# A change to a kernel

A Trainium2 kernel in Tile for eight cores. Each change is traced through the code before it is run; then its result is given, and at the end why.

## The inputs

From the reference program:

~~~python
kernel_name = 'mk_seq_preln_d1_jaxref_r8_760494'
~~~

The reference program's inputs, by name, type and shape, before any split over the cores:

~~~text
L0_attn_x: bfloat16 [1, 2048, 256]
L0_attn_W_qkv: bfloat16 [2048, 256]
L0_attn_W_z: bfloat16 [1024, 256]
L0_attn_W_b: bfloat16 [16, 256]
L0_attn_W_a: bfloat16 [16, 256]
L0_attn_W_out: bfloat16 [256, 1024]
L0_attn_conv_w: bfloat16 [2048, 1, 4]
L0_attn_dt_bias: bfloat16 [16]
L0_attn_A_log: bfloat16 [16]
L0_attn_norm_weight: bfloat16 [64]
L0_ffn_norm_w: bfloat16 [256]
L0_ffn_router_w: bfloat16 [32, 256]
L0_ffn_w1: bfloat16 [32, 256, 256]
L0_ffn_w2: bfloat16 [32, 128, 256]
L0_ffn_sg: bfloat16 [256, 256]
L0_ffn_su: bfloat16 [256, 256]
L0_ffn_sd: bfloat16 [256, 256]
~~~

## The kernel

This version passes the check below.

~~~python
import ml_dtypes
import numpy as np
import concourse.bass as bass
import concourse.tile as tile
from concourse import mybir
from concourse.kernels.custom_comms.mesh import (
    tile_mesh_allgather_device,
    tile_mesh_alltoall_device,
)
F32 = mybir.dt.float32
BF16 = mybir.dt.bfloat16
U16 = mybir.dt.uint16
ACTF = mybir.ActivationFunctionType
ALU = mybir.AluOpType
AX = mybir.AxisListType
GROUP = [list(range(8))]
ALL8 = ("core_a", "core_b", "hbm")
NT = 16
NB = 4
NE = 32
def input_shard_spec():
    return {
        "L0_attn_W_z": (ALL8, None),
        "L0_attn_W_b": (ALL8, None),
        "L0_attn_W_a": (ALL8, None),
        "L0_attn_dt_bias": (ALL8,),
        "L0_attn_A_log": (ALL8,),
    }
def _host_consts():
    i = np.arange(128)
    r = i % 64
    t = np.arange(64)
    same = (i[:, None] // 64) == (i[None, :] // 64)
    ident = np.eye(128, dtype=np.float32)
    idc = (r[:, None] == t[None, :]).astype(np.float32)
    neg = np.where(r[:, None] > t[None, :], -30000.0, 0.0).astype(np.float32)
    tri = (r[:, None] <= t[None, :]).astype(np.float32)
    tribd = (same & (i[:, None] <= i[None, :])).astype(np.float32)
    onesbd = same.astype(np.float32)
    cb = np.concatenate([ident, idc, neg], axis=1).astype(ml_dtypes.bfloat16)
    cf = np.concatenate([ident, onesbd, tribd, tri], axis=1).astype(np.float32)
    ms = []
    for k in range(6):
        s = 1 << k
        m = (
            (r[:, None] // (2 * s) == t[None, :] // (2 * s))
            & (r[:, None] % (2 * s) >= s)
            & (t[None, :] % (2 * s) < s)
        )
        ms.append(m.astype(np.uint16))
    return cb, cf, np.concatenate(ms, axis=1)
def bc(ap, shape):
    return ap.to_broadcast(shape)
def kernel(tc: tile.TileContext, ins: dict, outs: list, dbg=None) -> None:
    nc = tc.nc
    V, S, G, T = nc.vector, nc.scalar, nc.gpsimd, nc.tensor
    x = ins["L0_attn_x"]
    out = outs[0]
    cb_np, cf_np, mk_np = _host_consts()
    cb_d = nc.inline_tensor(cb_np, name="cb_const")
    cf_d = nc.inline_tensor(cf_np, name="cf_const")
    mk_d = nc.inline_tensor(mk_np, name="mk_const")
    with (
        tc.tile_pool(name="const", bufs=1) as cp,
        tc.tile_pool(name="work", bufs=2) as wp,
        tc.tile_pool(name="psw", bufs=6, space=bass.MemoryType.PSUM) as psw,
        tc.tile_pool(name="psc", bufs=2, space=bass.MemoryType.PSUM) as psc,
    ):
        def pw(shape, dt=F32):
            return psw.tile(shape, dt, tag="w", name="w")
        mh = cp.tile([128, 1], F32, name="mh")
        V.memset(mh[:], -0.5)
        def rsqrt(dst, src, eps):
            G.tensor_scalar(dst, src, eps, None, ALU.add)
            G.tensor_tensor(dst, dst, bc(mh[:], list(dst.shape)), ALU.pow)
        xs = cp.tile([128, NT, 256], BF16, name="xs")
        xv = x[0].rearrange("(j p) d -> p j d", p=128)
        for q in range(4):
            nc.sync.dma_start(out=xs[:, 4 * q : 4 * q + 4, :], in_=xv[:, 4 * q : 4 * q + 4, :])
        cb = cp.tile([128, 256], BF16, name="cb")
        nc.scalar.dma_start(out=cb[:], in_=cb_d[:, :])
        cf = cp.tile([128, 448], F32, name="cf")
        nc.scalar.dma_start(out=cf[:], in_=cf_d[:, :])
        mk = cp.tile([128, 6, 64], U16, name="mk")
        nc.scalar.dma_start(out=mk[:].rearrange("p a b -> p (a b)"), in_=mk_d[:, :])
        identb, idc, neg = cb[:, 0:128], cb[:, 128:192], cb[:, 192:256]
        identf, onesbd, tribd, tri = cf[:, 0:128], cf[:, 128:256], cf[:, 256:384], cf[:, 384:448]
        pid = nc.sync.partition_id()
        Wqkv, cw = ins["L0_attn_W_qkv"], ins["L0_attn_conv_w"]
        wqk = cp.tile([128, 256], BF16, name="wqk")
        wv = cp.tile([128, 256], BF16, name="wv")
        cwq = cp.tile([128, 4], BF16, name="cwq")
        cwv = cp.tile([128, 4], BF16, name="cwv")
        nc.sync.dma_start(out=wqk[0:64, :], in_=Wqkv[bass.ds(pid * 64, 64), :])
        nc.sync.dma_start(out=wqk[64:128, :], in_=Wqkv[bass.ds(pid * 64 + 512, 64), :])
        nc.sync.dma_start(out=wv[:], in_=Wqkv[bass.ds(pid * 128 + 1024, 128), :])
        nc.sync.dma_start(out=cwq[0:64, :], in_=cw[bass.ds(pid * 64, 64), 0, :])
        nc.sync.dma_start(out=cwq[64:128, :], in_=cw[bass.ds(pid * 64 + 512, 64), 0, :])
        nc.sync.dma_start(out=cwv[:], in_=cw[bass.ds(pid * 128 + 1024, 128), 0, :])
        wz = cp.tile([128, 256], BF16, name="wz")
        nc.scalar.dma_start(out=wz[:], in_=ins["L0_attn_W_z"][:, :])
        wba = cp.tile([4, 256], BF16, name="wba")
        nc.scalar.dma_start(out=wba[0:2, :], in_=ins["L0_attn_W_b"][:, :])
        nc.scalar.dma_start(out=wba[2:4, :], in_=ins["L0_attn_W_a"][:, :])
        dtA = cp.tile([128, 2, 2], BF16, name="dtA")
        nc.scalar.dma_start(out=dtA[:, 0, :], in_=ins["L0_attn_dt_bias"][:].partition_broadcast(128))
        nc.scalar.dma_start(out=dtA[:, 1, :], in_=ins["L0_attn_A_log"][:].partition_broadcast(128))
        xown = cp.tile([128, 2, 256], BF16, name="xown")
        for j in range(2):
            nc.sync.dma_start(out=xown[:, j, :], in_=x[0, bass.ds(pid * 128 + 1024 * j, 128), :])
        wo_n = cp.tile([128, 2, 1024], BF16, name="wo_n")
        nc.gpsimd.dma_start(out=wo_n[:], in_=ins["L0_attn_W_out"].rearrange("(a p) c -> p a c", p=128))
        nrm = cp.tile([128, 1], BF16, name="nrm")
        for h in range(2):
            nc.gpsimd.dma_start(out=nrm[64 * h : 64 * h + 64, :], in_=ins["L0_attn_norm_weight"][:].unsqueeze(1))
        fnw = cp.tile([128, 2], BF16, name="fnw")
        nc.gpsimd.dma_start(out=fnw[:], in_=ins["L0_ffn_norm_w"][:].rearrange("(k p) -> p k", p=128))
        rw = cp.tile([32, 256], BF16, name="rw")
        nc.gpsimd.dma_start(out=rw[:], in_=ins["L0_ffn_router_w"][:, :])
        w1 = cp.tile([128, NE + 2, 2, 256], BF16, name="w1")
        w2 = cp.tile([128, NE + 2, 256], BF16, name="w2")
        w1v = ins["L0_ffn_w1"].rearrange("e (k p) f -> p e k f", p=128)
        w2v = ins["L0_ffn_w2"].rearrange("e p f -> p e f")
        for q in range(8):
            for k in range(2):
                nc.gpsimd.dma_start(out=w1[:, 4 * q : 4 * q + 4, k, :], in_=w1v[:, 4 * q : 4 * q + 4, k, :])
            nc.gpsimd.dma_start(out=w2[:, 4 * q : 4 * q + 4, :], in_=w2v[:, 4 * q : 4 * q + 4, :])
        for i, nm in enumerate(("L0_ffn_sg", "L0_ffn_su")):
            v = ins[nm].rearrange("(k p) (e f) -> p e k f", p=128, e=2)
            for e in range(2):
                nc.gpsimd.dma_start(out=w1[:, NE + e, :, 128 * i : 128 * i + 128], in_=v[:, e, :, :])
        nc.gpsimd.dma_start(out=w2[:, NE : NE + 2, :], in_=ins["L0_ffn_sd"].rearrange("(e p) f -> p e f", p=128))
        cwf = cp.tile([128, 2, 4], F32, name="cwf")
        V.tensor_copy(cwf[:, 0, :], cwq[:])
        V.tensor_copy(cwf[:, 1, :], cwv[:])
        wsc = cp.tile([128, 2, 4, 256], BF16, name="wsc")
        for i, w in enumerate((wqk, wv)):
            for tap in range(4):
                V.tensor_scalar(wsc[:, i, tap, :], w[:], cwf[:, i, tap : tap + 1], None, ALU.mult)
        WT = cp.tile([128, 2, 4, 256], BF16, name="WT")
        for tap in range(4):
            ps = pw([128, 2, 2, 128], BF16)
            for i in range(2):
                for k in range(2):
                    T.transpose(ps[:, k, i, :], wsc[:, i, tap, 128 * k : 128 * k + 128], identb)
            S.copy(WT[:, :, tap, :], ps[:].rearrange("p k i c -> p k (i c)"))
        ZT = cp.tile([128, 2, 132], BF16, name="ZT")
        ps = pw([128, 2, 132], BF16)
        for k in range(2):
            T.transpose(ps[:, k, 0:128], wz[:, 128 * k : 128 * k + 128], identb)
            T.transpose(ps[:, k, 128:132], wba[:, 128 * k : 128 * k + 128], identb[0:4, 0:4])
        S.copy(ZT[:], ps[:])
        st = cp.tile([128, NT, 6], F32, name="st")
        mv = cp.tile([128, NT, 2], F32, name="mv")
        rs = cp.tile([128, NT], F32, name="rs")
        xn = cp.tile([128, NT, 256], BF16, name="xn")
        xT = cp.tile([128, 2, 2056], BF16, name="xT")
        V.memset(xT[:, :, 0:3], 0.0)
        for q in range(4):
            sl = slice(4 * q, 4 * q + 4)
            for j in range(4 * q, 4 * q + 4):
                V.bn_stats(st[:, j, :], xs[:, j, :])
                V.bn_aggr(mv[:, j, :], st[:, j, :])
            rsqrt(rs[:, sl], mv[:, sl, 1], 1e-5)
            for j in range(4 * q, 4 * q + 4):
                eng = G if j % 2 else V
                eng.tensor_scalar(xn[:, j, :], xs[:, j, :], mv[:, j, 0:1], rs[:, j : j + 1], ALU.subtract, ALU.mult)
            ps = pw([128, 2, 4, 128], BF16)
            for j in range(4):
                for k in range(2):
                    T.transpose(ps[:, k, j, :], xn[:, 4 * q + j, 128 * k : 128 * k + 128], identb)
            S.copy(xT[:, :, 3 + 512 * q : 3 + 512 * q + 512], ps[:].rearrange("p k j t -> p k (j t)"))
        ps = pw([128, NT, 4])
        for j in range(NT):
            for k in range(2):
                T.matmul(ps[:, j, :], lhsT=xT[:, k, 3 + 128 * j : 131 + 128 * j], rhs=ZT[:, k, 128:132],
                         start=(k == 0), stop=(k == 1))
        y4 = cp.tile([128, NT, 4], F32, name="y4")
        V.tensor_copy(y4[:, :, 0:2], ps[:, :, 0:2])
        V.tensor_tensor(y4[:, :, 2:4], ps[:, :, 2:4], bc(dtA[:, 0:1, :], [128, NT, 2]), ALU.add)
        ab = cp.tile([128, NT, 4], F32, name="ab")
        V.scalar_tensor_tensor(ab[:], y4[:], -1.0, y4[:], ALU.mult, ALU.min)
        nA = cp.tile([128, 1, 2], F32, name="nA")
        S.activation(nA[:, 0, :], dtA[:, 1, :], ACTF.Exp)
        S.activation(ab[:], ab[:], ACTF.Exp)
        S.activation(ab[:], ab[:], ACTF.Ln, bias=1.0)
        gg = cp.tile([128, NT, 2], F32, name="gg")
        lb = cp.tile([128, NT, 2], F32, name="lb")
        V.scalar_tensor_tensor(gg[:], y4[:, :, 2:4], 0.0, ab[:, :, 2:4], ALU.max, ALU.add)
        V.scalar_tensor_tensor(gg[:], gg[:], -1.0, bc(nA[:], [128, NT, 2]), ALU.mult, ALU.mult)
        V.scalar_tensor_tensor(lb[:], y4[:, :, 0:2], 0.0, ab[:, :, 0:2], ALU.min, ALU.subtract)
        ps = pw([128, 2, 32])
        ggf = gg[:].rearrange("p a b -> p (a b)")
        T.matmul(ps[:, 0, :], lhsT=tribd, rhs=ggf, start=True, stop=True)
        T.matmul(ps[:, 1, :], lhsT=onesbd, rhs=ggf, start=True, stop=True)
        cc = cp.tile([128, 32], F32, name="cc")
        ex = cp.tile([128, 3, 32], F32, name="ex")
        V.tensor_tensor(cc[:], lb[:].rearrange("p a b -> p (a b)"), ps[:, 0, :], ALU.subtract)
        V.tensor_copy(ex[:, 0:2, :], ps[:])
        V.tensor_tensor(ex[:, 2, :], ex[:, 1, :], cc[:], ALU.add)
        ee = cp.tile([128, 4, 32], F32, name="ee")
        S.activation(ee[:, 0:3, :], ex[:], ACTF.Exp)
        V.tensor_scalar(ee[:, 3, :], ee[:, 0, :], -1.0, None, ALU.mult)
        eG, eGC, eKB, eGn = ee[:, 0, :], ee[:, 1, :], ee[:, 2, :], ee[:, 3, :]
        YI = [[cp.tile([128, 8, 64], BF16, name=f"yi{k}_{b}") for k in range(6)] for b in range(2)]
        for b in range(2):
            for k in range(6):
                G.tensor_copy(YI[b][k][:], bc(idc.unsqueeze(1), [128, 8, 64]))
        Sst = cp.tile([128, NT + 1, 2, 64], BF16, name="Sst")
        V.memset(Sst[0:64, 0, :, :], 0.0)
        yTs = [cp.tile([128, 8, 128], BF16, name=f"yTs{j}") for j in range(2)]
        yR = [cp.tile([128, 8, 128], BF16, name=f"yR{j}") for j in range(2)]
        def tmm(ps, lhsT, rhs, **kw):
            for u in range(8):
                for c in range(2):
                    h = slice(64 * c, 64 * c + 64)
                    T.matmul(ps[h, u, :], lhsT=lhsT(h, u), rhs=rhs(h, u), start=True, stop=True)
        for b in range(NB):
            tok = 512 * b
            us = slice(8 * b, 8 * b + 8)
            par = b % 2
            sqk = wp.tile([128, 4, 2, 64], BF16, name="sqk")
            VK = wp.tile([128, 4, 2, 128], BF16, name="VK")
            KM = wp.tile([128, 4, 2, 128], BF16, name="KM")
            for hf in range(2):
                ps = pw([128, 2, 256])
                for pp in range(2):
                    n = 0
                    for tap in range(4):
                        for k in range(2):
                            c0 = tok + 128 * (2 * hf + pp) + tap
                            T.matmul(ps[:, pp, :], lhsT=xT[:, k, c0 : c0 + 128], rhs=WT[:, k, tap, :],
                                     start=(n == 0), stop=(n == 7))
                            n += 1
                th = wp.tile([128, 2, 256], BF16, name="th")
                S.activation(th[:], ps[:], ACTF.Tanh, scale=0.5)
                V.scalar_tensor_tensor(sqk[:, 2 * hf : 2 * hf + 2].rearrange("p a b c -> p a (b c)"),
                                       th[:, :, 0:128], 1.0, ps[:, :, 0:128], ALU.add, ALU.mult)
                V.scalar_tensor_tensor(VK[:, 2 * hf : 2 * hf + 2, :, 0:64],
                                       th[:, :, 128:256].rearrange("p a (b c) -> p a b c", b=2), 1.0,
                                       ps[:, :, 128:256].rearrange("p a (b c) -> p a b c", b=2), ALU.add, ALU.mult)
            ps = pw([128, 4, 128])
            for p in range(4):
                for k in range(2):
                    c0 = tok + 128 * p + 3
                    T.matmul(ps[:, p, :], lhsT=xT[:, k, c0 : c0 + 128], rhs=ZT[:, k, 0:128],
                             start=(k == 0), stop=(k == 1))
            thz = wp.tile([128, 4, 128], BF16, name="thz")
            zs = wp.tile([128, 8, 64], BF16, name="zs")
            S.activation(thz[:], ps[:], ACTF.Tanh, scale=0.5)
            V.scalar_tensor_tensor(zs[:].rearrange("p a b -> p (a b)"), thz[:].rearrange("p a b -> p (a b)"), 1.0,
                                   ps[:].rearrange("p a b -> p (a b)"), ALU.add, ALU.mult)
            sq = wp.tile([128, 8, 64], F32, name="sq", tag="sq")
            sv = sqk[:].rearrange("p a b c -> p (a b) c")
            G.tensor_tensor(sq[:], sv, sv, ALU.mult)
            ss = wp.tile([128, 8], F32, name="ss")
            V.tensor_reduce(ss[:], sq[:], AX.X, ALU.add)
            rn = wp.tile([128, 8], F32, name="rn")
            rsqrt(rn[:], ss[:], 4e-6)
            kq = wp.tile([128, 4, 2, 64], BF16, name="kq")
            V.tensor_tensor(kq[:].rearrange("p a b c -> p (a b) c"), sv, bc(rn[:].unsqueeze(2), [128, 8, 64]), ALU.mult)
            ps = pw([64, 4, 2, 2, 64], BF16)
            for p in range(4):
                T.transpose(ps[:, p, :, 0, :], kq[:, p, 1, :], identb)
                T.transpose(ps[:, p, :, 1, :], kq[:, p, 0, :], identb)
            kqT = wp.tile([64, 4, 2, 2, 64], BF16, name="kqT")
            S.copy(kqT[:], ps[:])
            trg = wp.tile([128, 8, 64], F32, name="trg")
            G.tensor_tensor(trg[:], bc(tri.unsqueeze(1), [128, 8, 64]), bc(ggf[:, us].unsqueeze(2), [128, 8, 64]), ALU.mult)
            ps = pw([128, 8, 64])
            T.matmul(ps[:], lhsT=onesbd, rhs=trg[:], start=True, stop=False)
            T.matmul(ps[:], lhsT=identf, rhs=bc(cc[:, us].unsqueeze(2), [128, 8, 64]), start=False, stop=False)
            T.matmul(ps[:], lhsT=identb, rhs=bc(neg.unsqueeze(1), [128, 8, 64]), start=False, stop=True)
            D = wp.tile([128, 4, 2, 64], BF16, name="D")
            S.activation(D[:].rearrange("p a b c -> p (a b) c"), ps[:], ACTF.Exp)
            kk = pw([128, 4, 2, 64])
            for p in range(4):
                for c in range(2):
                    T.matmul(kk[64 * c : 64 * c + 64, p, :, :], lhsT=kqT[:, p, c, 0, :], rhs=kqT[:, p, c, :, :],
                             start=True, stop=True)
            LT = wp.tile([128, 4, 2, 64], BF16, name="LT")
            for h in range(2):
                V.scalar_tensor_tensor(LT[:, :, h, :], kk[:, :, 0, :], -1.0, D[:, :, h, :], ALU.mult, ALU.mult)
                V.tensor_tensor(KM[:, :, h, 64:128], kk[:, :, 1, :], D[:, :, h, :], ALU.mult)
            GI = wp.tile([128, 8, 64], BF16, name="GI")
            DG = wp.tile([128, 8, 64], BF16, name="DG")
            idb = bc(idc.unsqueeze(1), [128, 8, 64])
            G.tensor_tensor(GI[:], idb, bc(eGC[:, us].unsqueeze(2), [128, 8, 64]), ALU.mult)
            G.tensor_tensor(DG[:], idb, bc(eG[:, us].unsqueeze(2), [128, 8, 64]), ALU.mult)
            e4n = eGn[:, us].rearrange("p (a h) -> p a h", h=2)
            e4k = eKB[:, us].rearrange("p (a h) -> p a h", h=2)
            for h in range(2):
                G.tensor_tensor(VK[:, :, h, 64:128], kq[:, :, 1, :], bc(e4n[:, :, h : h + 1], [128, 4, 64]), ALU.mult)
                G.tensor_tensor(KM[:, :, h, 0:64], kq[:, :, 1, :], bc(e4k[:, :, h : h + 1], [128, 4, 64]), ALU.mult)
            LTu = LT[:].rearrange("p a b c -> p (a b) c")
            VKu = VK[:].rearrange("p a b c -> p (a b) c")
            KMu = KM[:].rearrange("p a b c -> p (a b) c")
            X = XT = None
            for lv in range(6):
                yi = YI[par][lv]
                ps = pw([128, 8, 64])
                tmm(ps, lambda h, u: LTu[h, u, :], (lambda h, u: idc[h, :]) if X is None else (lambda h, u: X[h, u, :]))
                V.copy_predicated(yi[:], bc(mk[:, lv : lv + 1, :], [128, 8, 64]), ps[:])
                ps = pw([128, 8, 64])
                tmm(ps, lambda h, u: yi[h, u, :], (lambda h, u: idc[h, :]) if XT is None else (lambda h, u: XT[h, u, :]))
                XTn = wp.tile([128, 8, 64], BF16, name="XT")
                S.copy(XTn[:], ps[:])
                if lv == 0:
                    X = yi
                elif lv < 5:
                    ps = pw([128, 8, 64])
                    tmm(ps, lambda h, u: XT[h, u, :], lambda h, u: yi[h, u, :])
                    Xn = wp.tile([128, 8, 64], BF16, name="X")
                    (V.tensor_copy if lv % 2 else S.copy)(Xn[:], ps[:])
                    X = Xn
                XT = XTn
            UW = wp.tile([128, 8, 128], BF16, name="UW")
            AT = wp.tile([128, 8, 64], BF16, name="AT")
            QW = wp.tile([128, 8, 64], BF16, name="QW")
            for g in range(2):
                ps = pw([128, 4, 128])
                for u in range(4):
                    for c in range(2):
                        h = slice(64 * c, 64 * c + 64)
                        T.matmul(ps[h, u, :], lhsT=XT[h, 4 * g + u, :], rhs=VKu[h, 4 * g + u, :], start=True, stop=True)
                (V.tensor_copy if g else S.copy)(UW[:, 4 * g : 4 * g + 4, :], ps[:])
            for g in range(2):
                ps = pw([128, 4, 128])
                gs = slice(4 * g, 4 * g + 4)
                for u in range(4):
                    U = 4 * g + u
                    for c in range(2):
                        h = slice(64 * c, 64 * c + 64)
                        T.matmul(ps[h, u, :], lhsT=UW[h, U, 64:128], rhs=KMu[h, U, :], start=True, stop=False, skip_group_check=True)
                        T.matmul(ps[h, u, 64:128], lhsT=kq[h, U // 2, 0, :], rhs=DG[h, U, :], start=False, stop=True, skip_group_check=True)
                V.tensor_tensor(AT[:, gs, :], ps[:, :, 0:64], GI[:, gs, :], ALU.add)
                S.copy(QW[:, gs, :], ps[:, :, 64:128])
            for p in range(4):
                for c in range(2):
                    a = slice(64 * c, 64 * c + 64)
                    o = slice(64 - 64 * c, 128 - 64 * c)
                    cps = psc.tile([128, 2, 64], F32, tag="c", name="c")
                    for h in range(2):
                        T.matmul(cps[o, h, :], lhsT=KMu[a, 2 * p + h, 0:64], rhs=UW[a, 2 * p + h, 0:64],
                                 start=(h == 0), stop=False, skip_group_check=True)
                    for h in range(2):
                        T.matmul(cps[o, h, :], lhsT=AT[a, 2 * p + h, :], rhs=Sst[a, 4 * b + p, h, :],
                                 start=False, stop=(h == 1), skip_group_check=True)
                    V.tensor_copy(Sst[o, 4 * b + p + c, :, :], cps[o, :, :])
            ps = pw([128, 8, 64])
            for u in range(8):
                for c in range(2):
                    h = slice(64 * c, 64 * c + 64)
                    T.matmul(ps[h, u, :], lhsT=KMu[h, u, 64:128], rhs=UW[h, u, 0:64], start=True, stop=False)
                    T.matmul(ps[h, u, :], lhsT=QW[h, u, :], rhs=Sst[h, 4 * b + u // 2, u % 2, :], start=False, stop=True)
            so = wp.tile([128, 8, 64], F32, name="so", tag="sq")
            S.activation(so[:], ps[:], ACTF.Square)
            sr = wp.tile([128, 8], F32, name="sr")
            V.tensor_reduce(sr[:], so[:], AX.X, ALU.add)
            rr = wp.tile([128, 8], F32, name="rr")
            rsqrt(rr[:], sr[:], 0.016384)
            zr = wp.tile([128, 8, 64], BF16, name="zr")
            G.tensor_tensor(zr[:], zs[:], bc(rr[:].unsqueeze(2), [128, 8, 64]), ALU.mult)
            yy = wp.tile([128, 4, 128], BF16, name="yy")
            V.tensor_tensor(yy[:].rearrange("p a (b c) -> p (a b) c", b=2), ps[:], zr[:], ALU.mult)
            ps = pw([128, 4, 128], BF16)
            for p in range(4):
                T.transpose(ps[:, p, :], yy[:, p, :], identb)
            S.copy(yTs[b // 2][:, 4 * (b % 2) : 4 * (b % 2) + 4, :], ps[:])
            if dbg is not None and b == 0:
                for nm, t in (("ee", ee), ("D", D), ("LT", LT), ("XT", XT), ("UW", UW), ("AT", AT), ("QW", QW), ("yy", yy), ("kq", kq), ("VK", VK), ("Sst", Sst[:, 0:4])):
                    dbg(nm, t)
            if b % 2 == 1:
                tile_mesh_alltoall_device(tc, yR[b // 2][:], yTs[b // 2][:], replica_groups=GROUP)
        nrf = cp.tile([128, 1], F32, name="nrf")
        V.tensor_scalar(nrf[:], nrm[:], 4.0, None, ALU.mult)
        fnf = cp.tile([128, 2], F32, name="fnf")
        V.tensor_copy(fnf[:], fnw[:])
        WO = cp.tile([128, 8, 256], BF16, name="WO")
        for q in range(2):
            ps = pw([128, 4, 2, 128], BF16)
            for c in range(4):
                for a in range(2):
                    T.transpose(ps[:, c, a, :], wo_n[:, a, 128 * (4 * q + c) : 128 * (4 * q + c) + 128], identb)
            S.activation(WO[:, 4 * q : 4 * q + 4, :], ps[:].rearrange("p c a o -> p c (a o)"), ACTF.Copy, scale=nrf[:, 0:1])
        RT = cp.tile([128, 2, 32], BF16, name="RT")
        ps = pw([128, 2, 32], BF16)
        for k in range(2):
            T.transpose(ps[:, k, :], rw[:, 128 * k : 128 * k + 128], identb[0:32, 0:32])
        S.copy(RT[:], ps[:])
        hT = cp.tile([128, 2, 256], BF16, name="hT")
        wT = cp.tile([32, 256], BF16, name="wT")
        base = cp.tile([128, 2, 256], F32, name="base")
        for j in range(2):
            ps = pw([128, 256])
            for s in range(8):
                T.matmul(ps[:], lhsT=yR[j][:, s, :], rhs=WO[:, s, :], start=(s == 0), stop=(s == 7))
            x1 = wp.tile([128, 256], F32, name="x1")
            V.tensor_tensor(x1[:], ps[:], xown[:, j, :], ALU.add)
            s6 = wp.tile([128, 6], F32, name="s6")
            m2 = wp.tile([128, 2], F32, name="m2")
            V.bn_stats(s6[:], x1[:])
            V.bn_aggr(m2[:], s6[:])
            r1 = wp.tile([128, 4], F32, name="r1")
            rsqrt(r1[:, 0:1], m2[:, 1:2], 1e-5)
            V.tensor_scalar(r1[:, 1:2], r1[:, 0:1], r1[:, 0:1], m2[:, 1:2], ALU.mult, ALU.mult)
            rsqrt(r1[:, 2:3], r1[:, 1:2], 1e-6)
            h0 = wp.tile([128, 256], F32, name="h0")
            V.tensor_scalar(h0[:], x1[:], m2[:, 0:1], r1[:, 0:1], ALU.subtract, ALU.mult)
            G.tensor_tensor(base[:, j, :], x1[:], h0[:], ALU.add)
            fl = wp.tile([128, 256], BF16, name="fl")
            V.tensor_scalar(fl[:], h0[:], r1[:, 2:3], None, ALU.mult)
            ps = pw([128, 2, 128], BF16)
            for k in range(2):
                T.transpose(ps[:, k, :], fl[:, 128 * k : 128 * k + 128], identb)
            for k in range(2):
                V.tensor_scalar(hT[:, k, 128 * j : 128 * j + 128], ps[:, k, :], fnf[:, k : k + 1], None, ALU.mult)
            ps = pw([128, 32])
            for k in range(2):
                T.matmul(ps[:], lhsT=hT[:, k, 128 * j : 128 * j + 128], rhs=RT[:, k, :], start=(k == 0), stop=(k == 1))
            lg = wp.tile([128, 32], F32, name="lg")
            V.tensor_copy(lg[:], ps[:])
            m8 = wp.tile([128, 8], F32, name="m8")
            V.max(m8[:], lg[:])
            nm = wp.tile([128, 1], F32, name="nm")
            V.tensor_scalar(nm[:], m8[:, 0:1], -1.0, None, ALU.mult)
            er = wp.tile([128, 32], F32, name="er")
            S.activation(er[:], lg[:], ACTF.Exp, bias=nm[:, 0:1])
            em = wp.tile([128, 32], F32, name="em")
            V.scalar_tensor_tensor(em[:], lg[:], m8[:, 3:4], er[:], ALU.is_ge, ALU.mult)
            sm = wp.tile([128, 1], F32, name="sm")
            V.tensor_reduce(sm[:], em[:], AX.X, ALU.add)
            V.reciprocal(sm[:], sm[:])
            wt = wp.tile([128, 32], BF16, name="wt")
            V.tensor_scalar(wt[:], em[:], sm[:, 0:1], None, ALU.mult)
            ps = pw([32, 128], BF16)
            T.transpose(ps[:], wt[:], identb)
            V.tensor_copy(wT[:, 128 * j : 128 * j + 128], ps[:])
            if dbg is not None:
                dbg(f"x1_{j}", x1)
                dbg(f"wt_{j}", wt)
        acc = psc.tile([128, 2, 256], F32, tag="c", name="acc")
        NG = (NE + 2) // 2
        for g in range(NG):
            gp = pw([128, 2, 256])
            up = pw([128, 2, 256])
            for e in range(2):
                for k in range(2):
                    T.matmul(gp[:, e, :], lhsT=w1[:, 2 * g + e, k, 0:128], rhs=hT[:, k, :], start=(k == 0), stop=(k == 1))
                for k in range(2):
                    T.matmul(up[:, e, :], lhsT=w1[:, 2 * g + e, k, 128:256], rhs=hT[:, k, :], start=(k == 0), stop=(k == 1))
            sg = wp.tile([128, 2, 256], BF16, name="sg")
            S.activation(sg[:], gp[:], ACTF.Silu)
            ac = wp.tile([128, 2, 256], BF16, name="ac")
            if g < NE // 2:
                wbp = pw([128, 2, 256])
                for e in range(2):
                    T.matmul(wbp[:, e, :], lhsT=bc(identb[0:32, 2 * g + e : 2 * g + e + 1], [32, 128]), rhs=wT[:], start=True, stop=True)
                wb = wp.tile([128, 2, 256], BF16, name="wb")
                S.copy(wb[:], wbp[:])
                us_ = wp.tile([128, 2, 256], BF16, name="us_")
                V.tensor_tensor(us_[:], up[:], sg[:], ALU.mult)
                V.tensor_tensor(ac[:], us_[:], wb[:], ALU.mult)
            else:
                V.tensor_tensor(ac[:], up[:], sg[:], ALU.mult)
            for e in range(2):
                for j in range(2):
                    T.matmul(acc[:, j, :], lhsT=ac[:, e, 128 * j : 128 * j + 128], rhs=w2[:, 2 * g + e, :],
                             start=(g == 0 and e == 0 and j == 0), stop=(g == NG - 1 and e == 1), skip_group_check=True)
        fo = cp.tile([128, 2, 256], BF16, name="fo")
        V.tensor_tensor(fo[:], acc[:], base[:], ALU.add)
        ev = cp.tile([128, 8, 512], BF16, name="ev")
        tile_mesh_allgather_device(tc, ev[:], fo[:].rearrange("p a b -> p (a b)"), "R p f -> S p R f", replica_groups=GROUP)
        for j in range(2):
            nc.sync.dma_start(out=out[0, 1024 * j : 1024 * j + 1024, :].rearrange("(r p) d -> p r d", p=128),
                              in_=ev[:, :, 256 * j : 256 * j + 256])
~~~

## The check

Each version is built for the chip and then run in the instruction-level simulator with its race detector on. The run must end, and the outputs must be finite and agree with the reference within bounds. A version can fail by a data race, a semaphore race, a deadlock, NaN or inf, wrong values, a read of memory that it has not written, or a refusal by the build. The simulator fills memory that was never written with NaN and refuses most reads of bytes that still belong to an earlier tile. Tile gives a tile its slot at its first write; tiles of one tag take their slots in the order in which the code first writes them, while other ready work may be reordered; a deadlock over slots is found when the kernel is built.

## Change 1, to the kernel above

~~~diff
--- before.py
+++ after.py
@@ -63,77 +63,85 @@
     with (
         tc.tile_pool(name="const", bufs=1) as cp,
         tc.tile_pool(name="work", bufs=2) as wp,
-        tc.tile_pool(name="psw", bufs=6, space=bass.MemoryType.PSUM) as psw,
-        tc.tile_pool(name="psc", bufs=2, space=bass.MemoryType.PSUM) as psc,
+        tc.tile_pool(name="keep", bufs=4) as kp,
+        tc.tile_pool(name="psp", bufs=2, space=bass.MemoryType.PSUM) as psp,
+        tc.tile_pool(name="pss", bufs=3, space=bass.MemoryType.PSUM) as pss,
+        tc.tile_pool(name="pso", bufs=1, space=bass.MemoryType.PSUM) as pso,
+        tc.tile_pool(name="psc", bufs=1, space=bass.MemoryType.PSUM) as psc,
+        tc.tile_pool(name="psa", bufs=1, space=bass.MemoryType.PSUM) as psa,
     ):
         def pw(shape, dt=F32):
-            return psw.tile(shape, dt, tag="w", name="w")
+            return psp.tile(shape, dt, tag="p", name="p")
+        def pS(shape, dt=F32):
+            return pss.tile(shape, dt, tag="s", name="s")
+        def pO(shape, dt=F32):
+            return pso.tile(shape, dt, tag="o", name="o")
         mh = cp.tile([128, 1], F32, name="mh")
         V.memset(mh[:], -0.5)
         def rsqrt(dst, src, eps):
             G.tensor_scalar(dst, src, eps, None, ALU.add)
             G.tensor_tensor(dst, dst, bc(mh[:], list(dst.shape)), ALU.pow)
-        xs = cp.tile([128, NT, 256], BF16, name="xs")
+        xs = cp.tile([128, NT, 256], BF16, name="xs", tag="big8")
         xv = x[0].rearrange("(j p) d -> p j d", p=128)
         for q in range(4):
             nc.sync.dma_start(out=xs[:, 4 * q : 4 * q + 4, :], in_=xv[:, 4 * q : 4 * q + 4, :])
-        cb = cp.tile([128, 256], BF16, name="cb")
-        nc.scalar.dma_start(out=cb[:], in_=cb_d[:, :])
-        cf = cp.tile([128, 448], F32, name="cf")
-        nc.scalar.dma_start(out=cf[:], in_=cf_d[:, :])
-        mk = cp.tile([128, 6, 64], U16, name="mk")
-        nc.scalar.dma_start(out=mk[:].rearrange("p a b -> p (a b)"), in_=mk_d[:, :])
-        identb, idc, neg = cb[:, 0:128], cb[:, 128:192], cb[:, 192:256]
-        identf, onesbd, tribd, tri = cf[:, 0:128], cf[:, 128:256], cf[:, 256:384], cf[:, 384:448]
-        pid = nc.sync.partition_id()
+        pid = nc.scalar.partition_id()
         Wqkv, cw = ins["L0_attn_W_qkv"], ins["L0_attn_conv_w"]
         wqk = cp.tile([128, 256], BF16, name="wqk")
         wv = cp.tile([128, 256], BF16, name="wv")
         cwq = cp.tile([128, 4], BF16, name="cwq")
         cwv = cp.tile([128, 4], BF16, name="cwv")
-        nc.sync.dma_start(out=wqk[0:64, :], in_=Wqkv[bass.ds(pid * 64, 64), :])
-        nc.sync.dma_start(out=wqk[64:128, :], in_=Wqkv[bass.ds(pid * 64 + 512, 64), :])
-        nc.sync.dma_start(out=wv[:], in_=Wqkv[bass.ds(pid * 128 + 1024, 128), :])
-        nc.sync.dma_start(out=cwq[0:64, :], in_=cw[bass.ds(pid * 64, 64), 0, :])
-        nc.sync.dma_start(out=cwq[64:128, :], in_=cw[bass.ds(pid * 64 + 512, 64), 0, :])
-        nc.sync.dma_start(out=cwv[:], in_=cw[bass.ds(pid * 128 + 1024, 128), 0, :])
+        cb = cp.tile([128, 256], BF16, name="cb")
+        nc.scalar.dma_start(out=wqk[0:64, :], in_=Wqkv[bass.ds(pid * 64, 64), :])
+        nc.scalar.dma_start(out=wqk[64:128, :], in_=Wqkv[bass.ds(pid * 64 + 512, 64), :])
+        nc.scalar.dma_start(out=cwq[0:64, :], in_=cw[bass.ds(pid * 64, 64), 0, :])
+        nc.scalar.dma_start(out=cwq[64:128, :], in_=cw[bass.ds(pid * 64 + 512, 64), 0, :])
+        nc.scalar.dma_start(out=wv[:], in_=Wqkv[bass.ds(pid * 128 + 1024, 128), :])
+        nc.scalar.dma_start(out=cwv[:], in_=cw[bass.ds(pid * 128 + 1024, 128), 0, :])
+        nc.gpsimd.dma_start(out=cb[:], in_=cb_d[:, :])
         wz = cp.tile([128, 256], BF16, name="wz")
-        nc.scalar.dma_start(out=wz[:], in_=ins["L0_attn_W_z"][:, :])
+        nc.gpsimd.dma_start(out=wz[:], in_=ins["L0_attn_W_z"][:, :])
         wba = cp.tile([4, 256], BF16, name="wba")
-        nc.scalar.dma_start(out=wba[0:2, :], in_=ins["L0_attn_W_b"][:, :])
-        nc.scalar.dma_start(out=wba[2:4, :], in_=ins["L0_attn_W_a"][:, :])
+        nc.gpsimd.dma_start(out=wba[0:2, :], in_=ins["L0_attn_W_b"][:, :])
+        nc.gpsimd.dma_start(out=wba[2:4, :], in_=ins["L0_attn_W_a"][:, :])
+        cf = cp.tile([128, 448], F32, name="cf")
+        nc.sync.dma_start(out=cf[:], in_=cf_d[:, :])
+        mk = cp.tile([128, 6, 64], U16, name="mk")
+        nc.sync.dma_start(out=mk[:].rearrange("p a b -> p (a b)"), in_=mk_d[:, :])
+        identb, idc, neg = cb[:, 0:128], cb[:, 128:192], cb[:, 192:256]
+        identf, onesbd, tribd, tri = cf[:, 0:128], cf[:, 128:256], cf[:, 256:384], cf[:, 384:448]
         dtA = cp.tile([128, 2, 2], BF16, name="dtA")
-        nc.scalar.dma_start(out=dtA[:, 0, :], in_=ins["L0_attn_dt_bias"][:].partition_broadcast(128))
-        nc.scalar.dma_start(out=dtA[:, 1, :], in_=ins["L0_attn_A_log"][:].partition_broadcast(128))
+        nc.sync.dma_start(out=dtA[:, 0, :], in_=ins["L0_attn_dt_bias"][:].partition_broadcast(128))
+        nc.sync.dma_start(out=dtA[:, 1, :], in_=ins["L0_attn_A_log"][:].partition_broadcast(128))
+        nrm = cp.tile([128, 1], BF16, name="nrm")
+        for h in range(2):
+            nc.sync.dma_start(out=nrm[64 * h : 64 * h + 64, :], in_=ins["L0_attn_norm_weight"][:].unsqueeze(1))
+        fnw = cp.tile([128, 2], BF16, name="fnw")
+        nc.sync.dma_start(out=fnw[:], in_=ins["L0_ffn_norm_w"][:].rearrange("(k p) -> p k", p=128))
+        rw = cp.tile([32, 256], BF16, name="rw")
+        nc.sync.dma_start(out=rw[:], in_=ins["L0_ffn_router_w"][:, :])
+        wo_n = cp.tile([128, 2, 1024], BF16, name="wo_n", tag="big4")
+        nc.sync.dma_start(out=wo_n[:], in_=ins["L0_attn_W_out"].rearrange("(a p) c -> p a c", p=128))
         xown = cp.tile([128, 2, 256], BF16, name="xown")
         for j in range(2):
-            nc.sync.dma_start(out=xown[:, j, :], in_=x[0, bass.ds(pid * 128 + 1024 * j, 128), :])
-        wo_n = cp.tile([128, 2, 1024], BF16, name="wo_n")
-        nc.gpsimd.dma_start(out=wo_n[:], in_=ins["L0_attn_W_out"].rearrange("(a p) c -> p a c", p=128))
-        nrm = cp.tile([128, 1], BF16, name="nrm")
-        for h in range(2):
-            nc.gpsimd.dma_start(out=nrm[64 * h : 64 * h + 64, :], in_=ins["L0_attn_norm_weight"][:].unsqueeze(1))
-        fnw = cp.tile([128, 2], BF16, name="fnw")
-        nc.gpsimd.dma_start(out=fnw[:], in_=ins["L0_ffn_norm_w"][:].rearrange("(k p) -> p k", p=128))
-        rw = cp.tile([32, 256], BF16, name="rw")
-        nc.gpsimd.dma_start(out=rw[:], in_=ins["L0_ffn_router_w"][:, :])
+            nc.scalar.dma_start(out=xown[:, j, :], in_=x[0, bass.ds(pid * 128 + 1024 * j, 128), :])
         w1 = cp.tile([128, NE + 2, 2, 256], BF16, name="w1")
         w2 = cp.tile([128, NE + 2, 256], BF16, name="w2")
-        w1v = ins["L0_ffn_w1"].rearrange("e (k p) f -> p e k f", p=128)
+        w1v = ins["L0_ffn_w1"].rearrange("e (k p) f -> p (e k) f", p=128)
+        w1f = w1[:].rearrange("p e k f -> p (e k) f")
         w2v = ins["L0_ffn_w2"].rearrange("e p f -> p e f")
-        for q in range(8):
-            for k in range(2):
-                nc.gpsimd.dma_start(out=w1[:, 4 * q : 4 * q + 4, k, :], in_=w1v[:, 4 * q : 4 * q + 4, k, :])
-            nc.gpsimd.dma_start(out=w2[:, 4 * q : 4 * q + 4, :], in_=w2v[:, 4 * q : 4 * q + 4, :])
+        for q in range(4):
+            nc.sync.dma_start(out=w1f[:, 16 * q : 16 * q + 16, :], in_=w1v[:, 16 * q : 16 * q + 16, :])
+            nc.sync.dma_start(out=w2[:, 8 * q : 8 * q + 8, :], in_=w2v[:, 8 * q : 8 * q + 8, :])
         for i, nm in enumerate(("L0_ffn_sg", "L0_ffn_su")):
             v = ins[nm].rearrange("(k p) (e f) -> p e k f", p=128, e=2)
             for e in range(2):
-                nc.gpsimd.dma_start(out=w1[:, NE + e, :, 128 * i : 128 * i + 128], in_=v[:, e, :, :])
-        nc.gpsimd.dma_start(out=w2[:, NE : NE + 2, :], in_=ins["L0_ffn_sd"].rearrange("(e p) f -> p e f", p=128))
+                nc.sync.dma_start(out=w1[:, NE + e, :, 128 * i : 128 * i + 128], in_=v[:, e, :, :])
+        nc.sync.dma_start(out=w2[:, NE : NE + 2, :], in_=ins["L0_ffn_sd"].rearrange("(e p) f -> p e f", p=128))
         cwf = cp.tile([128, 2, 4], F32, name="cwf")
         V.tensor_copy(cwf[:, 0, :], cwq[:])
         V.tensor_copy(cwf[:, 1, :], cwv[:])
-        wsc = cp.tile([128, 2, 4, 256], BF16, name="wsc")
+        wsc = cp.tile([128, 2, 4, 256], BF16, name="wsc", tag="big4")
         for i, w in enumerate((wqk, wv)):
             for tap in range(4):
                 V.tensor_scalar(wsc[:, i, tap, :], w[:], cwf[:, i, tap : tap + 1], None, ALU.mult)
@@ -153,7 +161,7 @@
         st = cp.tile([128, NT, 6], F32, name="st")
         mv = cp.tile([128, NT, 2], F32, name="mv")
         rs = cp.tile([128, NT], F32, name="rs")
-        xn = cp.tile([128, NT, 256], BF16, name="xn")
+        nb = cp.tile([128, NT], F32, name="nb")
         xT = cp.tile([128, 2, 2056], BF16, name="xT")
         V.memset(xT[:, :, 0:3], 0.0)
         for q in range(4):
@@ -162,13 +170,16 @@
                 V.bn_stats(st[:, j, :], xs[:, j, :])
                 V.bn_aggr(mv[:, j, :], st[:, j, :])
             rsqrt(rs[:, sl], mv[:, sl, 1], 1e-5)
+            V.scalar_tensor_tensor(nb[:, sl], mv[:, sl, 0], -1.0, rs[:, sl], ALU.mult, ALU.mult)
             for j in range(4 * q, 4 * q + 4):
-                eng = G if j % 2 else V
-                eng.tensor_scalar(xn[:, j, :], xs[:, j, :], mv[:, j, 0:1], rs[:, j : j + 1], ALU.subtract, ALU.mult)
+                if j % 2 == 0:
+                    V.tensor_scalar(xs[:, j, :], xs[:, j, :], mv[:, j, 0:1], rs[:, j : j + 1], ALU.subtract, ALU.mult)
+                else:
+                    S.activation(xs[:, j, :], xs[:, j, :], ACTF.Identity, bias=nb[:, j : j + 1], scale=rs[:, j : j + 1])
             ps = pw([128, 2, 4, 128], BF16)
             for j in range(4):
                 for k in range(2):
-                    T.transpose(ps[:, k, j, :], xn[:, 4 * q + j, 128 * k : 128 * k + 128], identb)
+                    T.transpose(ps[:, k, j, :], xs[:, 4 * q + j, 128 * k : 128 * k + 128], identb)
             S.copy(xT[:, :, 3 + 512 * q : 3 + 512 * q + 512], ps[:].rearrange("p k j t -> p k (j t)"))
         ps = pw([128, NT, 4])
         for j in range(NT):
@@ -215,13 +226,14 @@
                 for c in range(2):
                     h = slice(64 * c, 64 * c + 64)
                     T.matmul(ps[h, u, :], lhsT=lhsT(h, u), rhs=rhs(h, u), start=True, stop=True)
-        for b in range(NB):
+        st8 = {}
+        def prep(b):
             tok = 512 * b
             us = slice(8 * b, 8 * b + 8)
             par = b % 2
             sqk = wp.tile([128, 4, 2, 64], BF16, name="sqk")
-            VK = wp.tile([128, 4, 2, 128], BF16, name="VK")
-            KM = wp.tile([128, 4, 2, 128], BF16, name="KM")
+            VK = kp.tile([128, 4, 2, 128], BF16, name="VK")
+            KM = kp.tile([128, 4, 2, 128], BF16, name="KM")
             for hf in range(2):
                 ps = pw([128, 2, 256])
                 for pp in range(2):
@@ -246,7 +258,7 @@
                     T.matmul(ps[:, p, :], lhsT=xT[:, k, c0 : c0 + 128], rhs=ZT[:, k, 0:128],
                              start=(k == 0), stop=(k == 1))
             thz = wp.tile([128, 4, 128], BF16, name="thz")
-            zs = wp.tile([128, 8, 64], BF16, name="zs")
+            zs = kp.tile([128, 8, 64], BF16, name="zs")
             S.activation(thz[:], ps[:], ACTF.Tanh, scale=0.5)
             V.scalar_tensor_tensor(zs[:].rearrange("p a b -> p (a b)"), thz[:].rearrange("p a b -> p (a b)"), 1.0,
                                    ps[:].rearrange("p a b -> p (a b)"), ALU.add, ALU.mult)
@@ -257,7 +269,7 @@
             V.tensor_reduce(ss[:], sq[:], AX.X, ALU.add)
             rn = wp.tile([128, 8], F32, name="rn")
             rsqrt(rn[:], ss[:], 4e-6)
-            kq = wp.tile([128, 4, 2, 64], BF16, name="kq")
+            kq = kp.tile([128, 4, 2, 64], BF16, name="kq")
             V.tensor_tensor(kq[:].rearrange("p a b c -> p (a b) c"), sv, bc(rn[:].unsqueeze(2), [128, 8, 64]), ALU.mult)
             ps = pw([64, 4, 2, 2, 64], BF16)
             for p in range(4):
@@ -278,12 +290,12 @@
                 for c in range(2):
                     T.matmul(kk[64 * c : 64 * c + 64, p, :, :], lhsT=kqT[:, p, c, 0, :], rhs=kqT[:, p, c, :, :],
                              start=True, stop=True)
-            LT = wp.tile([128, 4, 2, 64], BF16, name="LT")
+            LT = kp.tile([128, 4, 2, 64], BF16, name="LT")
             for h in range(2):
                 V.scalar_tensor_tensor(LT[:, :, h, :], kk[:, :, 0, :], -1.0, D[:, :, h, :], ALU.mult, ALU.mult)
                 V.tensor_tensor(KM[:, :, h, 64:128], kk[:, :, 1, :], D[:, :, h, :], ALU.mult)
-            GI = wp.tile([128, 8, 64], BF16, name="GI")
-            DG = wp.tile([128, 8, 64], BF16, name="DG")
+            GI = kp.tile([128, 8, 64], BF16, name="GI")
+            DG = kp.tile([128, 8, 64], BF16, name="DG")
             idb = bc(idc.unsqueeze(1), [128, 8, 64])
             G.tensor_tensor(GI[:], idb, bc(eGC[:, us].unsqueeze(2), [128, 8, 64]), ALU.mult)
             G.tensor_tensor(DG[:], idb, bc(eG[:, us].unsqueeze(2), [128, 8, 64]), ALU.mult)
@@ -292,40 +304,52 @@
             for h in range(2):
                 G.tensor_tensor(VK[:, :, h, 64:128], kq[:, :, 1, :], bc(e4n[:, :, h : h + 1], [128, 4, 64]), ALU.mult)
                 G.tensor_tensor(KM[:, :, h, 0:64], kq[:, :, 1, :], bc(e4k[:, :, h : h + 1], [128, 4, 64]), ALU.mult)
-            LTu = LT[:].rearrange("p a b c -> p (a b) c")
+            st8[b] = dict(VK=VK, KM=KM, kq=kq, zs=zs, GI=GI, DG=DG, LT=LT)
+        def solve(bs):
+            X = {b: None for b in bs}
+            XT = {b: None for b in bs}
+            for lv in range(6):
+                for b in bs:
+                    yi = YI[b % 2][lv]
+                    LTu = st8[b]["LT"][:].rearrange("p a b c -> p (a b) c")
+                    x_, xt_ = X[b], XT[b]
+                    ps = pS([128, 8, 64])
+                    tmm(ps, lambda h, u: LTu[h, u, :], (lambda h, u: idc[h, :]) if x_ is None else (lambda h, u: x_[h, u, :]))
+                    V.copy_predicated(yi[:], bc(mk[:, lv : lv + 1, :], [128, 8, 64]), ps[:])
+                for b in bs:
+                    yi = YI[b % 2][lv]
+                    x_, xt_ = X[b], XT[b]
+                    ps = pS([128, 8, 64])
+                    tmm(ps, lambda h, u: yi[h, u, :], (lambda h, u: idc[h, :]) if xt_ is None else (lambda h, u: xt_[h, u, :]))
+                    XTn = (kp if lv == 5 else wp).tile([128, 8, 64], BF16, name="XTf" if lv == 5 else f"XT{b % 2}")
+                    S.copy(XTn[:], ps[:])
+                    if lv == 0:
+                        X[b] = yi
+                    elif lv < 5:
+                        ps = pS([128, 8, 64])
+                        tmm(ps, lambda h, u: xt_[h, u, :], lambda h, u: yi[h, u, :])
+                        Xn = wp.tile([128, 8, 64], BF16, name=f"X{b % 2}")
+                        (V.tensor_copy if lv % 2 else S.copy)(Xn[:], ps[:])
+                        X[b] = Xn
+                    XT[b] = XTn
+            for b in bs:
+                st8[b]["XT"] = XT[b]
+        def post(b):
+            VK, KM, kq, zs, GI, DG, XT = (st8[b][n] for n in ("VK", "KM", "kq", "zs", "GI", "DG", "XT"))
             VKu = VK[:].rearrange("p a b c -> p (a b) c")
             KMu = KM[:].rearrange("p a b c -> p (a b) c")
-            X = XT = None
-            for lv in range(6):
-                yi = YI[par][lv]
-                ps = pw([128, 8, 64])
-                tmm(ps, lambda h, u: LTu[h, u, :], (lambda h, u: idc[h, :]) if X is None else (lambda h, u: X[h, u, :]))
-                V.copy_predicated(yi[:], bc(mk[:, lv : lv + 1, :], [128, 8, 64]), ps[:])
-                ps = pw([128, 8, 64])
-                tmm(ps, lambda h, u: yi[h, u, :], (lambda h, u: idc[h, :]) if XT is None else (lambda h, u: XT[h, u, :]))
-                XTn = wp.tile([128, 8, 64], BF16, name="XT")
-                S.copy(XTn[:], ps[:])
-                if lv == 0:
-                    X = yi
-                elif lv < 5:
-                    ps = pw([128, 8, 64])
-                    tmm(ps, lambda h, u: XT[h, u, :], lambda h, u: yi[h, u, :])
-                    Xn = wp.tile([128, 8, 64], BF16, name="X")
-                    (V.tensor_copy if lv % 2 else S.copy)(Xn[:], ps[:])
-                    X = Xn
-                XT = XTn
             UW = wp.tile([128, 8, 128], BF16, name="UW")
             AT = wp.tile([128, 8, 64], BF16, name="AT")
             QW = wp.tile([128, 8, 64], BF16, name="QW")
             for g in range(2):
-                ps = pw([128, 4, 128])
+                ps = pO([128, 4, 128])
                 for u in range(4):
                     for c in range(2):
                         h = slice(64 * c, 64 * c + 64)
                         T.matmul(ps[h, u, :], lhsT=XT[h, 4 * g + u, :], rhs=VKu[h, 4 * g + u, :], start=True, stop=True)
                 (V.tensor_copy if g else S.copy)(UW[:, 4 * g : 4 * g + 4, :], ps[:])
             for g in range(2):
-                ps = pw([128, 4, 128])
+                ps = pO([128, 4, 128])
                 gs = slice(4 * g, 4 * g + 4)
                 for u in range(4):
                     U = 4 * g + u
@@ -347,7 +371,7 @@
                         T.matmul(cps[o, h, :], lhsT=AT[a, 2 * p + h, :], rhs=Sst[a, 4 * b + p, h, :],
                                  start=False, stop=(h == 1), skip_group_check=True)
                     V.tensor_copy(Sst[o, 4 * b + p + c, :, :], cps[o, :, :])
-            ps = pw([128, 8, 64])
+            ps = pO([128, 8, 64])
             for u in range(8):
                 for c in range(2):
                     h = slice(64 * c, 64 * c + 64)
@@ -363,15 +387,25 @@
             G.tensor_tensor(zr[:], zs[:], bc(rr[:].unsqueeze(2), [128, 8, 64]), ALU.mult)
             yy = wp.tile([128, 4, 128], BF16, name="yy")
             V.tensor_tensor(yy[:].rearrange("p a (b c) -> p (a b) c", b=2), ps[:], zr[:], ALU.mult)
-            ps = pw([128, 4, 128], BF16)
+            ps = pO([128, 4, 128], BF16)
             for p in range(4):
                 T.transpose(ps[:, p, :], yy[:, p, :], identb)
             S.copy(yTs[b // 2][:, 4 * (b % 2) : 4 * (b % 2) + 4, :], ps[:])
             if dbg is not None and b == 0:
-                for nm, t in (("ee", ee), ("D", D), ("LT", LT), ("XT", XT), ("UW", UW), ("AT", AT), ("QW", QW), ("yy", yy), ("kq", kq), ("VK", VK), ("Sst", Sst[:, 0:4])):
+                for nm, t in (("ee", ee), ("LT", st8[b]["LT"]), ("XT", XT), ("UW", UW), ("AT", AT), ("QW", QW), ("yy", yy), ("kq", kq), ("VK", VK), ("Sst", Sst[:, 0:4])):
                     dbg(nm, t)
             if b % 2 == 1:
                 tile_mesh_alltoall_device(tc, yR[b // 2][:], yTs[b // 2][:], replica_groups=GROUP)
+        prep(0)
+        prep(1)
+        solve([0, 1])
+        prep(2)
+        prep(3)
+        post(0)
+        post(1)
+        solve([2, 3])
+        post(2)
+        post(3)
         nrf = cp.tile([128, 1], F32, name="nrf")
         V.tensor_scalar(nrf[:], nrm[:], 4.0, None, ALU.mult)
         fnf = cp.tile([128, 2], F32, name="fnf")
@@ -395,7 +429,7 @@
             ps = pw([128, 256])
             for s in range(8):
                 T.matmul(ps[:], lhsT=yR[j][:, s, :], rhs=WO[:, s, :], start=(s == 0), stop=(s == 7))
-            x1 = wp.tile([128, 256], F32, name="x1")
+            x1 = wp.tile([128, 256], F32, name="x1", tag="sq")
             V.tensor_tensor(x1[:], ps[:], xown[:, j, :], ALU.add)
             s6 = wp.tile([128, 6], F32, name="s6")
             m2 = wp.tile([128, 2], F32, name="m2")
@@ -405,7 +439,7 @@
             rsqrt(r1[:, 0:1], m2[:, 1:2], 1e-5)
             V.tensor_scalar(r1[:, 1:2], r1[:, 0:1], r1[:, 0:1], m2[:, 1:2], ALU.mult, ALU.mult)
             rsqrt(r1[:, 2:3], r1[:, 1:2], 1e-6)
-            h0 = wp.tile([128, 256], F32, name="h0")
+            h0 = wp.tile([128, 256], F32, name="h0", tag="trg")
             V.tensor_scalar(h0[:], x1[:], m2[:, 0:1], r1[:, 0:1], ALU.subtract, ALU.mult)
             G.tensor_tensor(base[:, j, :], x1[:], h0[:], ALU.add)
             fl = wp.tile([128, 256], BF16, name="fl")
@@ -439,26 +473,26 @@
             if dbg is not None:
                 dbg(f"x1_{j}", x1)
                 dbg(f"wt_{j}", wt)
-        acc = psc.tile([128, 2, 256], F32, tag="c", name="acc")
+        acc = psa.tile([128, 2, 256], F32, tag="a", name="acc")
         NG = (NE + 2) // 2
         for g in range(NG):
-            gp = pw([128, 2, 256])
+            gp = pS([128, 2, 256])
             up = pw([128, 2, 256])
             for e in range(2):
                 for k in range(2):
                     T.matmul(gp[:, e, :], lhsT=w1[:, 2 * g + e, k, 0:128], rhs=hT[:, k, :], start=(k == 0), stop=(k == 1))
                 for k in range(2):
                     T.matmul(up[:, e, :], lhsT=w1[:, 2 * g + e, k, 128:256], rhs=hT[:, k, :], start=(k == 0), stop=(k == 1))
-            sg = wp.tile([128, 2, 256], BF16, name="sg")
+            sg = wp.tile([128, 2, 256], BF16, name="sg", tag="th")
             S.activation(sg[:], gp[:], ACTF.Silu)
-            ac = wp.tile([128, 2, 256], BF16, name="ac")
+            ac = wp.tile([128, 2, 256], BF16, name="ac", tag="yy")
             if g < NE // 2:
                 wbp = pw([128, 2, 256])
                 for e in range(2):
                     T.matmul(wbp[:, e, :], lhsT=bc(identb[0:32, 2 * g + e : 2 * g + e + 1], [32, 128]), rhs=wT[:], start=True, stop=True)
-                wb = wp.tile([128, 2, 256], BF16, name="wb")
+                wb = wp.tile([128, 2, 256], BF16, name="wb", tag="zr")
                 S.copy(wb[:], wbp[:])
-                us_ = wp.tile([128, 2, 256], BF16, name="us_")
+                us_ = wp.tile([128, 2, 256], BF16, name="us_", tag="thz")
                 V.tensor_tensor(us_[:], up[:], sg[:], ALU.mult)
                 V.tensor_tensor(ac[:], us_[:], wb[:], ALU.mult)
             else:
@@ -469,7 +503,7 @@
                              start=(g == 0 and e == 0 and j == 0), stop=(g == NG - 1 and e == 1), skip_group_check=True)
         fo = cp.tile([128, 2, 256], BF16, name="fo")
         V.tensor_tensor(fo[:], acc[:], base[:], ALU.add)
-        ev = cp.tile([128, 8, 512], BF16, name="ev")
+        ev = cp.tile([128, 8, 512], BF16, name="ev", tag="big8")
         tile_mesh_allgather_device(tc, ev[:], fo[:].rearrange("p a b -> p (a b)"), "R p f -> S p R f", replica_groups=GROUP)
         for j in range(2):
             nc.sync.dma_start(out=out[0, 1024 * j : 1024 * j + 1024, :].rearrange("(r p) d -> p r d", p=128),
~~~

### Trace

1. Hunks in order.
   - Pools: PSUM "p" 2, "s" 3, "o" 1, "c" 1, "a" 1; new SBUF pool `keep`, 4 bufs.
   - Loads: `xs` takes tag `big8`; `pid` moves to the scalar queue; `cb`, `wz`, `wba` go to gpsimd; `cf`, `mk`, `dtA`, `nrm`, `fnw`, `rw`, `wo_n`, `w1`, `w2` go to sync. `wo_n` takes tag `big4` in `cp` (bufs=1). `w1` is loaded through a merged `(e k)` view.
   - `wsc` takes tag `big4` too.
   - Norm: `xn` is removed, `xs` is normalised in place, `nb` is new, and odd tiles use S with `Identity`.
   - The batch loop is split into `prep`, `solve`, `post`; long-lived tiles move to `kp`.
   - Tail: tags `sq`, `trg`, `th`, `yy`, `zr`, `thz` are reused; `acc` moves to `psa`; `ev` takes `big8`.

2. PSUM count: 2 + 3 + 1 + 1 + 1 = 8 tiles. The largest, `[128, 8, 64]` F32, is 2048 bytes, one bank. Eight banks exist per partition, as the Trainium skill's PSUM page states, so the pools fit exactly.

3. Loads. Is `w1v` "e (k p) f -> p (e k) f" mergeable? The k step is 128 rows and the e step is 256 rows = 2 × 128, so `(e k)` is one dim of 68 on the tile side and 64 on the source side. For q = 0 it covers rows 0–15 (experts 0–7), and for q = 3 rows 48–63 (experts 24–31). Experts 32 and 33 come from the sg/su loads as before. `w2` takes 8q..8q+8, 32 in all. `pid` is used only in scalar DMAs, matching `nc.scalar.partition_id()`. These agree.

4. Tag `big4`. Both `wo_n`, `[128, 2, 1024]` BF16 = 4096 bytes, and `wsc`, `[128, 2, 4, 256]` BF16 = 4096 bytes, share one slot, because `cp` has bufs=1. First writes in code order:
   - `nc.sync.dma_start(out=wo_n[:], ...)`, in the load section;
   - `V.tensor_scalar(wsc[:, i, tap, :], w[:], ...)`, after all loads.
   So `wo_n` gets the slot, and `wsc` gets it only after the last reader of `wo_n`. Where is that reader? It is `T.transpose(ps[:, c, a, :], wo_n[:, a, ...], identb)` in the `WO` loop, after `post(3)`.

5. Can the reader run early, ahead of the attention? Its own inputs are only `wo_n` and `identb`, so data alone would allow it. Its destination is `ps = pw([128, 4, 2, 128], BF16)`, a tile of tag "p". Tiles of one tag are first written in code order. The first "p" tile in the kernel is in the WT loop: `ps = pw([128, 2, 2, 128], BF16)`, first written by `T.transpose(ps[:, k, i, :], wsc[:, i, tap, ...], identb)`, tap = 0. That write reads `wsc`. Following the chain:
   - `wsc` needs the `big4` slot, held by `wo_n`;
   - `wo_n` is freed by the `WO` transposes for q = 0 and q = 1;
   - their tag "p" tiles come after the WT "p" tiles;
   - the WT "p" tiles are first written from `wsc`.
   This is a closed cycle. Two "p" bufs do not help, since the order and not the count blocks it. Reversing the first writes of `wo_n` and `wsc` is excluded by the same rule on `big4`.

6. In the version before, `wo_n` and `wsc` had default tags, their own names, so no slot linked them. The cycle comes from the shared tag together with the place of `wo_n`'s load.

7. Tag `big8`: `xs` first, `ev` last. The last readers of `xs` are the transposes in the norm loop, and `ev` is first written by the allgather at the end, which depends on those. No cycle. Sizes are 16·256·2 = 8192 and 8·512·2 = 8192.

8. Norm in place. `nb` = −mean · rs, then `Identity(rs·x + nb)` equals (x − mean)·rs. Operands `bias=nb[:, j : j + 1]` and `scale=rs[:, j : j + 1]` are `[128, 1]` pointers, which ScalarE takes. `bn_stats` reads each `xs[:, j, :]` before the overwrite, and Tile tracks that WAR dependency. `nb` is written before being read.

9. `solve([0, 1])`: at lv 0 two "s" tiles feed `copy_predicated`, then per b one for `XTn`. At lv 1 each b adds one for `Xn`. Each is drained by a copy that depends only on its own matmuls, so 3 slots rotate. Does `XT0` with 2 bufs suffice? At lv 2 the new tile needs the lv 0 one freed; its readers are the lv 1 `XTn` and `Xn` matmuls, which come earlier. At lv 5 `XTf` goes to `kp`. The lambdas use `x_`, `xt_` and `yi` of the current trip and are called at once. `YI` reused for b = 2 is overwritten only under the same mask. That holds.

10. `post` with one "o" slot: the UW tiles, the AT/QW tiles, the output tile and the transpose tile are each read before the next needs the slot. The output tile's last reader is the `yy` multiply, and the transpose tile follows. `kp` tiles: four batches, 4 bufs, so no reuse. Post order is 0, 1, 2, 3, so the `Sst` chain is kept.

11. Tail: `up` and `wbp` take the two "p" slots, and `gp` takes "s". `us_` needs only `up` and `sg`, and `wb` needs `wbp`; both drain. `th`, `zr`, `thz` and `yy` tiles are 1024 bytes each, matching `[128, 2, 256]` BF16. SBUF use: roughly 120 KB in `cp`, 41 KB in `kp` and 42 KB in `wp`, about 203 KB of about 212,800 bytes; the collectives' own use is not printed, so nothing is claimed from it.

12. Weighing: only step 5 ends in a fault, and it does not depend on timing, because both orderings are fixed by tag. The forecast is that the build would find that `wsc` can never get its slot, before any value is computed.

Verdict before the run: it deadlocks (chance of passing: 4 in 100).

### Result

The version deadlocked.

~~~text
concourse.bass_interp.DeadlockException: Deadlock detected!
Tile wsc_181 (needed by I-182, InstTensorScalarPtr from kernel.py::147) is waiting for a slot of tag 'big4' of pool 'const' (bufs=1); all of that tag's slots are held by wo_n_158.
If the tiles on a line above must be live at the same time, raise bufs= for their tag or give some of them another tag.
Core 0, ins I-192, InstMatmult from kernel.py::153 deadlocked waiting for instruction I-182, InstTensorScalarPtr from kernel.py::147 to complete in instruction I-192
Core 0, ins I-193, InstMatmult from kernel.py::153 deadlocked waiting for instruction I-182, InstTensorScalarPtr from kernel.py::147 to complete in instruction I-193
Core 0, ins I-193, InstMatmult from kernel.py::153 deadlocked waiting for instruction I-192, InstMatmult from kernel.py::153 to start in instruction I-193
Core 0, ins I-194, InstMatmult from kernel.py::153 deadlocked waiting for instruction I-192, InstMatmult from kernel.py::153 to start in instruction I-194
Core 0, ins I-195, InstMatmult from kernel.py::153 deadlocked waiting for instruction I-194, InstMatmult from /
~~~

## Trying a fix

Step 5 found this: `wsc_181`, needed by I-182, waits for the one slot of `big4`, held by `wo_n_158`. One repair is to let `wsc` be written and read first; moving the `wo_n` load below the `WT` loop does so and keeps the shared tag.

~~~diff
--- before.py
+++ after.py
@@ -121,6 +121,4 @@
         rw = cp.tile([32, 256], BF16, name="rw")
         nc.sync.dma_start(out=rw[:], in_=ins["L0_ffn_router_w"][:, :])
-        wo_n = cp.tile([128, 2, 1024], BF16, name="wo_n", tag="big4")
-        nc.sync.dma_start(out=wo_n[:], in_=ins["L0_attn_W_out"].rearrange("(a p) c -> p a c", p=128))
         xown = cp.tile([128, 2, 256], BF16, name="xown")
         for j in range(2):
@@ -153,4 +151,6 @@
                     T.transpose(ps[:, k, i, :], wsc[:, i, tap, 128 * k : 128 * k + 128], identb)
             S.copy(WT[:, :, tap, :], ps[:].rearrange("p k i c -> p k (i c)"))
+        wo_n = cp.tile([128, 2, 1024], BF16, name="wo_n", tag="big4")
+        nc.sync.dma_start(out=wo_n[:], in_=ins["L0_attn_W_out"].rearrange("(a p) c -> p a c", p=128))
         ZT = cp.tile([128, 2, 132], BF16, name="ZT")
         ps = pw([128, 2, 132], BF16)
~~~

`wsc` now takes `big4` first, its last readers are the `WT` transposes, and only then does the `wo_n` load write the slot, long before the `WO` loop reads it. No byte is added. The tags `big8`, `sq`, `trg`, `th`, `yy`, `zr` and `thz` hold tiles whose readers come before the next first write. What remains is a fault hidden until now: the space left for the collectives, about 8 KB per partition, or the remote writes into `ev` on the bytes of `xs`. Passing is more likely. Chance of passing: 84 in 100.

The patched version passed the check.

The run confirms that the patched version builds and agrees with the reference; it was not run on a chip. The patch cures the fault and keeps the shared tag. It gives up the early load: the load of `wo_n` now stands after those of `w1` and `w2` in the code, on the sync queue, and can start only once the `WT` transposes have read `wsc`. A separate tag for `wo_n` would be another place to mend, at 4096 bytes more per partition.

## Why change 1 failed

With `bufs=1`, a second tile of a tag gets the slot only after the last reader of the first, so that reader must not depend on the second tile. The order of first writes within a tag comes from the stated check, the path back through tag "p" from the code. Before the change, `wo_n` and `wsc` had default tags and a slot each, so the early load held nothing up.

On a chip. The build stops while the instructions are being ordered, so no program exists and nothing reaches a chip.

The trace in hindsight. The forecast was right. Steps 4 and 5 decided it: one `big4` slot, `wo_n` written first, and the return path through tag "p".

Step 9 counts the "s" tiles of lv 0 and lv 1 correctly; by `elif lv < 5` the extra `Xn` tile comes at lv 1 to 4 and not at lv 5. Its phrase "depends only on its own matmuls" is too strong: `copy_predicated` also reads `mk` and waits for earlier accesses to its `YI` tile, and the copies into `XTn` and `Xn` also need a slot of their own tags. All of these come earlier in the code, so the conclusion that the three slots rotate stands.

Step 11's "about 203 KB" was a rough estimate, with the collectives' use left out. The patched version keeps the same tiles and tags and passes, so space, the eight PSUM banks, the in-place norm, the slot rotations and the reuse of the bytes of `xs` for `ev` are settled as far as the check goes.

To carry over. When two tiles are put under one tag with a single buffer, check that the first one's last reader can run before the second's first write, following the order of every other tag that reader needs, PSUM tags included.
